# A change to a kernel

A Trainium2 kernel in raw Bass. Each change is traced through the code before it is run; then its result is given, and at the end why.

## The inputs

From the reference program:

~~~python
kernel_name = 'mk_gnn_resnorm_d4_gnn_r64_0cca1a'
~~~

The reference program's inputs, by name, type and shape:

~~~text
x: float32 [50000, 128]
src: int32 [25000]
dst: int32 [25000]
edge_type_9: int32 [25000]
edge_weight: float32 [25000]
L0_gnn_Wq: float32 [128, 128]
L0_gnn_bq: float32 [128]
L0_gnn_Wk: float32 [128, 128]
L0_gnn_bk: float32 [128]
L0_gnn_Wv: float32 [128, 128]
L0_gnn_bv: float32 [128]
L0_gnn_Ws: float32 [128, 128]
L0_gnn_bs: float32 [128]
L0_gnn_Wg: float32 [384, 1]
L0_gnn_bg: float32 [1]
L0_gnn_gamma: float32 [128]
L0_gnn_beta: float32 [128]
L0_gnn_alpha: float32 []
L1_gnn_pool_w: float32 [128, 128]
L1_gnn_pool_b: float32 [128]
L1_gnn_final_w: float32 [128, 256]
L1_gnn_final_b: float32 [128]
L2_gnn_W_msg: float32 [128, 128]
L2_gnn_b_msg: float32 [128]
L2_gnn_edge_embed: float32 [9, 128]
L2_gnn_W_ih: float32 [384, 128]
L2_gnn_W_hh: float32 [384, 128]
L2_gnn_b_ih: float32 [384]
L2_gnn_b_hh: float32 [384]
L3_gnn_W: float32 [2, 128, 128]
L3_gnn_att_src: float32 [2, 128]
L3_gnn_att_dst: float32 [2, 128]
L3_gnn_bias: float32 [2, 128]
L3_gnn_gamma: float32 [2, 128]
L3_gnn_beta: float32 [2, 128]
~~~

## The kernel

This version passes the check below. Parts that the changes do not touch are left out, as marked.

~~~python
from contextlib import ExitStack
import concourse.bass as bass
from concourse import mybir
F32 = mybir.dt.float32
BF16 = mybir.dt.bfloat16
I32 = mybir.dt.int32
ALU = mybir.AluOpType
ACT = mybir.ActivationFunctionType
P = 128
N_PASSES = 99
U = 8
BIG = 1e30
NO_ROW = 65536
PAD_DST = 60000
EPS = 1e-5
SLOPE = 0.2
class Step:
    def __init__(self, h, u):
        self.h, self.u = h, u
    def back(self, k):
        t = self.u - k
        return Step(self.h + t // U if t < 0 else self.h, t % U)
    @property
    def index(self):
        return self.h * U + self.u
    def exists(self, n):
        return not isinstance(self.h, int) or 0 <= self.index < n
class Signal:
    def __init__(self, sem, steps, before):
        self.sem, self.steps, self.before = sem, steps, before
    def at(self, step):
        return self.sem, step.h * U + (step.u + 1 + self.before)
    def end(self):
        return self.sem, self.before + self.steps
class DmaSignals:
    def __init__(self, sems, steps, dmas, before):
        self.sems, self.steps, self.unit, self.before = sems, steps, 16 * dmas, before
    def sem(self, step):
        return self.sems[step.u]
    def at(self, step):
        return self.sems[step.u], step.h * self.unit + (self.unit + self.before[step.u])
    def end(self):
        return [(s, self.before[u] + self.unit * ((self.steps - u + U - 1) // U)) for u, s in enumerate(self.sems)]
class Ring(list):
    def __getitem__(self, u):
        return list.__getitem__(self, u % len(self))
def run_steps(eng, n, lag, body, first=2):
    last = (n - 1) // U
    for j in range(first * U):
        body(Step(j // U, j % U))
    with eng.Fori(first, last) as h:
        for u in range(U):
            body(Step(h, u))
    for j in range(last * U, n + lag):
        body(Step(j // U, j % U))
def gnn_kernel(nc, x, src, dst, edge_type, edge_weight,
# ... lines 57 to 60 left out
    N, H = x.shape
    E = src.shape[0]
    HEADS = 4
    HEAD = H // HEADS
    TYPES = edge_embed.shape[0]
    L3 = W3.shape[0]
    EB = 512
    ET = EB // P
    EG = -(-E // EB)
    EPAD = EG * EB
    TILES = EPAD // P
    W0 = H + 2
    G = 4
    NB = -(-N // (G * P))
# ... lines 75 to 78 left out
    with ctx:
        def sb(name, shape, dt=F32):
            return ctx.enter_context(nc.sbuf_tensor(name, shape, dt))
        def ring(name, shape, depth, dt=F32):
            whole = sb(name, [shape[0], depth, *shape[1:]], dt)
            return Ring(whole[:, i] for i in range(depth))
        def sem(name):
            return ctx.enter_context(nc.semaphore(name))
        def dram(name, shape, dt=F32):
            return nc.dram_tensor(name, shape, dt, kind="Internal").ap()
# ... lines 89 to 97 left out
        psum = ctx.enter_context(nc.psum_tensor("psum", [P, 8, 512], F32))
# ... lines 99 to 105 left out
        one = sb("one", [P, P])
# ... lines 107 to 114 left out
        BQ, BK, BV, BS, BPOOL, WG, ASRC, ADST = 0, 1, 2, 3, 4, 5, 8, 10
# ... lines 116 to 155 left out
        def x_ring(kind):
            return x_in if kind == "n3" else x_deep
        n1 = ring("n1", [P, G, P], 4)
        n2 = ring("n2", [P, G, P], 4)
        n3 = ring("n3", [P, G, P], 2)
# ... lines 161 to 164 left out
        small = ring("small", [P, 16, G], 4)
        stats = ring("stats", [P, 2, G, 6], 2)
        mv = ring("mv", [P, 2, G, 2], 4)
        neg_mean = ring("neg_mean", [P, 2, G], 4)
        var_eps = ring("var_eps", [P, 2, G], 4)
# ... lines 170 to 189 left out
        NAMES = {
# ... lines 191 to 193 left out
            "e3": softmax_edges + "sloped h_projected",
            "n0": "turned copied product z gate gated mix stats mv scaled shifted act residual sum stats2 mv2 "
                  "moments rstd shift norm out",
            "n1": "turned copied product sum stats mv moments rstd shift out",
            "n2": "turned copied product gates rn npre n diff zd hn sum stats mv moments rstd shift out",
            "n3": "turned copied product sloped z top pair exp s0 s1 inv coef own xb y1 y2 stats mv moments rstd "
                  "shift norm scaled out",
        }
        DMAS = {
# ... lines 203 to 205 left out
            "e3": {"table": 2, "src": ET, "dst": ET, "scattered": ET},
            "n0": {"loaded": 2, "stored": 1}, "n1": {"loaded": 2, "stored": 1}, "n2": {"loaded": 2, "stored": 1},
            "n3": {"loaded": 2, "stored": 1},
        }
        passes = [("e0", 0), ("n0", 0), ("e1", 0), ("n1", 0), ("e2", 0), ("n2", 0)]
        for l in range(L3):
            passes += [("e3", l), ("n3", l)]
        sems, value = {}, {}
        def pass_signals(kind, turn):
            steps = EG if kind[0] == "e" else NB2 if kind == "n2" else NB
            names, dmas = NAMES[kind], dict(DMAS[kind])
            if kind == "n3" and turn == L3 - 1:
                names += " sum stats2 mv2 out2"
                dmas["res"] = 1
            powers = steps + {"n0": 5, "n1": 0, "n2": 1, "n3": 4}.get(kind, 0)
            found = {}
            for name in names.split():
                key = ("edge_" if kind[0] == "e" else "node_") + name
                if key not in sems:
                    sems[key], value[key] = sem(key), 0
                found[name] = Signal(sems[key], powers if name in ("moments", "rstd", "shift") else steps, value[key])
                value[key] += found[name].steps
            for name, n in dmas.items():
                key = ("edge_" if kind[0] == "e" else "node_") + name
                if key not in sems:
                    sems[key], value[key] = [sem(f"{key}{u}") for u in range(U)], [0] * U
                found[name] = DmaSignals(sems[key], steps, n, value[key])
                value[key] = [v for _, v in found[name].end()]
            return found
        LAG = {"n0": 6, "n1": 2, "n2": 3, "n3": 5}
        STORE = {"n0": 8, "n1": 5, "n2": 6, "n3": 8}
        S = {p: pass_signals(*p) for p in passes}
        PREP_LISTS, PREP_TABLE, PREP_TURNED, PREP_ALL = 1, 2, 3, 13
        N_WEIGHTS = 48
        x_of = {("e0", 0): x, ("n0", 0): (x, xa), ("e1", 0): xa, ("n1", 0): (xa, xb),
                ("e2", 0): xb, ("n2", 0): (xb, xa), ("e3", 0): xa, ("n3", 0): (xa, xb),
                ("e3", 1): xb, ("n3", 1): (xb, out)}
        def node_rows(a, step, g, nb, width):
            if isinstance(step.h, int):
                base = min(step.index * g * P, N - g * P)
            else:
                base = step.index * (g * P)
            flat = a.rearrange("n f -> (n f)")
            return flat[bass.ds(base * width, g * P * width)].rearrange("(p k) -> p k", p=P)
        def settled(eng):
            eng.sem_inc(s_settled, 1)
        block = ctx.enter_context(nc.Block())
        @block.sync
        def _(sp):
            n_w = [0]
            def load(to, frm):
                sp.dma_start(to, frm).then_inc(s_weights, 16)
                n_w[0] += 1
# ... lines 259 to 286 left out
            load(w_nat[:, HH:HH + 3, :], W_hh.rearrange("(c o) i -> o c i", c=3))
            load(w_nat[:, W3_T:W3_T + L3, :], W3.rearrange("l i o -> i l o"))
            for c, v in ((BQ, bq), (BK, bk), (BV, bv), (BS, bs), (BPOOL, pool_b)):
                load(cols[:, c:c + 1], v.unsqueeze(1))
            for c in range(3):
                load(cols[:, WG + c:WG + c + 1], Wg[c * P:(c + 1) * P, :])
            for l in range(L3):
                load(cols[:, ASRC + l:ASRC + l + 1], att_src[l].unsqueeze(1))
                load(cols[:, ADST + l:ADST + l + 1], att_dst[l].unsqueeze(1))
# ... lines 296 to 300 left out
            load(wide[:, BET0, :], beta0.partition_broadcast(P))
            for l in range(L3):
                load(wide[:, BIAS3 + l, :], bias3[l].partition_broadcast(P))
                load(wide[:, GAM3 + l, :], gamma3[l].partition_broadcast(P))
# ... lines 305 to 318 left out
                def body(step):
                    u = step.u
                    if step.back(4).exists(EG):
                        sp.wait_ge(*s["scattered"].at(step.back(4)))
                    settled(sp)
                    sp.dma_start(etab[u][:, :], edge_table[:, bass.ds(step.index * (4 * ET), 4 * ET)]
                                 ).then_inc(s["table"].sem(step), 16)
                    sp.dma_start(dstb[u][:, :], dst_pad[bass.ds(step.index * EB, EB + 1)].partition_broadcast(P)
                                 ).then_inc(s["table"].sem(step), 16)
                    if kind == "e2":
                        sp.dma_start(typeb[u][0:TYPES, :],
                                     type_pad[bass.ds(step.index * EB, EB)].partition_broadcast(TYPES)
                                     ).then_inc(s["table"].sem(step), 16)
                run_steps(sp, EG, 0, body)
            def node_moves(kind, turn):
# ... lines 334 to 342 left out
                def body(step):
                    if step.exists(nb):
                        u = step.u
                        if step.back(x_depth).exists(nb):
                            sp.wait_ge(*s[x_last].at(step.back(x_depth)))
                            settled(sp)
                        sp.dma_start(x_ring(kind)[u][:, 0:g, :].rearrange("p g f -> p (g f)"), node_rows(x_now, step, g, nb, H)
                                     ).then_inc(s["loaded"].sem(step), 16)
                        if step.back(4).exists(nb):
                            sp.wait_ge(*s[msg_last].at(step.back(4)))
                            settled(sp)
                        to = msg_in[u][:, 0:g, :] if w == W0 else msg_in[u][:, :, :].rearrange(
                            "p g f -> p (g f)")[:, 0:g * H]
                        if w == W0:
                            to = to.rearrange("p g f -> p (g f)")
                        sp.dma_start(to, node_rows(msgs, step, g, nb, w)).then_inc(s["loaded"].sem(step), 16)
                    late = step.back(3)
                    if out_sig == "out2" and late.exists(nb):
                        if late.back(4).exists(nb):
                            sp.wait_ge(*s["sum"].at(late.back(4)))
                            settled(sp)
                        sp.dma_start(x_res[late.u][:, :, :].rearrange("p g f -> p (g f)"),
                                     node_rows(xa, late, g, nb, H)).then_inc(s["res"].sem(late), 16)
                    done = step.back(STORE[kind])
                    if done.exists(nb):
                        sp.wait_ge(*s[out_sig].at(done))
                        if isinstance(done.h, int) and done.index == nb - 1:
                            sp.wait_ge(*s["stored"].at(done.back(1)))
                        settled(sp)
                        sp.dma_start(node_rows(x_new, done, g, nb, H),
                                     y_out[done.u][:, 0:g, :].rearrange("p g f -> p (g f)")
                                     ).then_inc(s["stored"].sem(done), 16)
# ... lines 375 to 380 left out
        def _(pool):
# ... lines 382 to 396 left out
            def edge_moves(kind, turn):
# ... lines 398 to 403 left out
                if kind != "e0":
                    before = passes[passes.index((kind, turn)) - 1]
                    for s_, v_ in S[before]["stored"].end():
                        pool.wait_ge(s_, v_)
                def body(step):
                    u = step.u
                    if step.exists(EG):
                        pool.wait_ge(*s["table"].at(step))
                        if step.back(4).exists(EG):
                            pool.wait_ge(*s["turned_src"].at(step.back(4)))
                        settled(pool)
                        for k in range(ET):
                            gp.indirect_dma_start(
                                out=x_src[u][:, k, :], out_offset=None, in_=x_now,
                                in_offset=bass.IndirectOffsetOnAxis(ap=etab[u][:, k:k + 1], axis=0),
                            ).then_inc(s["src"].sem(step), 16)
                        if kind in ("e0", "e3"):
                            if step.back(4).exists(EG):
                                pool.wait_ge(*s["turned_dst"].at(step.back(4)))
                            settled(pool)
                            for k in range(ET):
                                gp.indirect_dma_start(
                                    out=x_dst[u][:, k, :], out_offset=None, in_=x_now,
                                    in_offset=bass.IndirectOffsetOnAxis(ap=etab[u][:, ET + k:ET + k + 1], axis=0),
                                ).then_inc(s["dst"].sem(step), 16)
                    done = step.back(2)
                    if done.exists(EG):
                        pool.wait_ge(*s["copied"].at(done))
                        if kind == "e0" and isinstance(done.h, int) and done.index == 0:
                            pool.wait_ge(s_fill_att, 16 * 25)
                        settled(pool)
                        for k in range(ET):
                            rows_k = (row_out[done.u][:, k, :] if w == W0 else
                                      row_out[done.u][:, :, :].rearrange("p t f -> p (t f)")[:, k * H:(k + 1) * H])
                            gp.indirect_dma_start(
                                out=target,
                                out_offset=bass.IndirectOffsetOnAxis(ap=etab[done.u][:, 2 * ET + k:2 * ET + k + 1], axis=0),
                                in_=rows_k, in_offset=None, bounds_check=N - 1, oob_is_err=False,
                            ).then_inc(s["scattered"].sem(done), 16)
                run_steps(pool, EG, 2, body)
            def powers(s, step, first, second, nb, g):
                u = step.u
                one = step.back(first).exists(nb)
                two = second is not None and step.back(second).exists(nb)
                k = 1 if second is None else 2
                if one:
                    pool.wait_ge(*s["mv"].at(step.back(first)))
                if two:
                    pool.wait_ge(*s["mv2"].at(step.back(second)))
                settled(pool)
                gp.tensor_scalar(neg_mean[u][:, 0:k, 0:g], mv[u][:, 0:k, 0:g, 0], -1.0, None, ALU.mult)
                gp.tensor_scalar(var_eps[u][:, 0:k, 0:g], mv[u][:, 0:k, 0:g, 1], EPS, None, ALU.add
                                 ).then_inc(s["moments"].sem, 1)
                pool.wait_ge(*s["moments"].at(step))
                gp.tensor_tensor(rstd[u][:, 0:k, 0:g], var_eps[u][:, 0:k, 0:g], neg_half[:, 0:k, 0:g], ALU.pow
                                 ).then_inc(s["rstd"].sem, 1)
                pool.wait_ge(*s["rstd"].at(step))
                gp.tensor_tensor(shift[u][:, 0:k, 0:g], neg_mean[u][:, 0:k, 0:g], rstd[u][:, 0:k, 0:g], ALU.mult
                                 ).then_inc(s["shift"].sem, 1)
            def along(i):
                return wide[:, i, :].unsqueeze(1).broadcast_to([P, G, P])
            def node_0(turn):
                s = S["n0", 0]
                def body(step):
                    four, five = step.back(4), step.back(5)
                    if four.exists(NB):
                        pool.wait_ge(*s["norm"].at(four))
                        gp.tensor_tensor(n2[four.u], n2[four.u], along(GAM0), ALU.mult).then_inc(s["scaled"].sem, 1)
                    if five.exists(NB):
                        pool.wait_ge(*s["act"].at(five))
                        gp.tensor_tensor(n3[five.u % 2], n3[five.u % 2], x_deep[five.u], ALU.add
                                         ).then_inc(s["residual"].sem, 1)
                    powers(s, step, 2, 5, NB, G)
                pool.wait_ge(s_prep, PREP_ALL)
                run_steps(pool, NB, 5, body)
            def node_1(turn):
                s = S["n1", 0]
                run_steps(pool, NB, 0, lambda step: powers(s, step, 0, None, NB, G))
            def node_2(turn):
                s = S["n2", 0]
                def body(step):
                    one = step.back(1)
                    if one.exists(NB2):
                        pool.wait_ge(*s["n"].at(one))
                        pool.wait_ge(*s["diff"].at(one))
                        gp.tensor_tensor(n2[one.u][:, 0:G2, :], n2[one.u][:, 0:G2, :], x_deep[one.u][:, 0:G2, :], ALU.add
                                         ).then_inc(s["hn"].sem, 1)
                    powers(s, step, 1, None, NB2, G2)
                run_steps(pool, NB2, 1, body)
            def node_3(turn):
                s = S["n3", turn]
                final = turn == L3 - 1
                def body(step):
                    u = step.u
                    four = step.back(4)
                    if four.exists(NB):
                        pool.wait_ge(*s["norm"].at(four))
                        gp.tensor_tensor(n2[four.u], n2[four.u], along(GAM3 + turn), ALU.mult
                                         ).then_inc(s["scaled"].sem, 1)
                    if step.exists(NB):
                        pool.wait_ge(*s["loaded"].at(step))
                        gp.tensor_tensor(n1[u], x_in[u], along(BIAS3 + turn), ALU.add).then_inc(s["xb"].sem, 1)
                    powers(s, step, 2, 4 if final else None, NB, G)
                run_steps(pool, NB, 4, body)
            nodes = {"n0": node_0, "n1": node_1, "n2": node_2, "n3": node_3}
            for kind, turn in passes[:N_PASSES]:
                if kind[0] == "e":
                    edge_moves(kind, turn)
                else:
                    nodes[kind](turn)
        @block.tensor
        def _(pe):
            te = nc.tensor
# ... lines 517 to 528 left out
            te.matmul(banks[0][:, 0:1], wT[:, WS_T, :], gate_w[:, 0:1], start=True, stop=True)
            for l in range(L3):
                te.matmul(banks[0][:, 1 + l:2 + l], wT[:, W3_T + l, :], cols[:, ASRC + l:ASRC + l + 1],
                          start=True, stop=True)
                te.matmul(banks[0][:, 1 + L3 + l:2 + L3 + l], wT[:, W3_T + l, :], cols[:, ADST + l:ADST + l + 1],
                          start=True, stop=True)
            te.matmul(banks[0][:, 5:6], bs_wide[:, :], gate_w[:, 0:1], start=True, stop=True).then_inc(s_turned, 1)
            pe.wait_ge(s_prep, PREP_ALL)
            def turn_edges(s, step, turn, which, bank, rows_in, ready, s_ready):
                pe.wait_ge(*ready)
                if step.back(1).exists(EG):
                    pe.wait_ge(*s["copied_" + which].at(step.back(1)))
                for k in range(ET):
                    last = te.transpose(banks[bank][:, k * P:(k + 1) * P], rows_in[:, k, :], ident[:, :])
                last.then_inc(s_ready.sem, 1)
# ... lines 544 to 629 left out
            def node(kind, turn):
# ... lines 631 to 649 left out
                def products_of(now):
# ... lines 651 to 653 left out
                    if two.exists(nb):
                        pe.wait_ge(*s[{"n0": "gated", "n1": "sum", "n2": "npre", "n3": "own"}[kind]].at(two))
                    if kind == "n0":
                        te.matmul(banks[2 + d][:, :], ones_bf[:, :], split[:, 0, :], start=True, stop=True)
# ... lines 658 to 689 left out
                def body(step):
                    turn_rows(step)
                    if step.back(1).exists(nb):
                        products_of(step.back(1))
# ... lines 694 to 697 left out
        def _(act):
            sc = nc.scalar
            def fill(a, w, tile_, signal, j):
                v = a.rearrange("(p q) w -> p (q w)", p=80)
                act.dma_start(v[:, bass.ds(j * (25 * w), 25 * w)], tile_).then_inc(signal, 16)
# ... lines 703 to 707 left out
            def edge(kind, turn):
                s = S[kind, turn]
                def body(step):
                    d = step.u % 2
                    two, before = step.back(2), step.back(1)
                    last_step = isinstance(step.h, int) and step.index == EG - 1
                    if kind == "e0" and step.exists(EG) and (step.u % 2 == 1 or last_step):
                        fill(msg_rows, H, zeros_msg[:, :], s_fill_msg, step.h * (U // 2) + step.u // 2)
                    if step.exists(EG):
                        act.wait_ge(*s["turned_src"].at(step))
                        if two.exists(EG):
                            act.wait_ge(*s["h_projected" if kind == "e3" else "projected"].at(two))
                        sc.copy(srcT[d][:, :], banks[0][:, :]).then_inc(s["copied_src"].sem, 1)
                        if kind in ("e0", "e3"):
                            act.wait_ge(*s["turned_dst"].at(step))
                            sc.copy(dstT[d][:, :], banks[1][:, :]).then_inc(s["copied_dst"].sem, 1)
                        act.wait_ge(*s["projected"].at(step))
                        if kind == "e0":
                            if two.exists(EG):
                                act.wait_ge(*s["prod"].at(two))
                            sc.activation(e2[d][:, :], banks[2][:, :], ACT.Identity, bias=cols[:, BQ:BQ + 1]
                                          ).then_inc(s["q"].sem, 1)
                        elif kind == "e1":
                            if two.exists(EG):
                                act.wait_ge(*s["acc"].at(two))
                            sc.activation(e1[d][:, :], banks[2][:, :], ACT.Relu, bias=cols[:, BPOOL:BPOOL + 1]
                                          ).then_inc(s["act"].sem, 1)
                        elif kind == "e3":
                            if two.exists(EG):
                                act.wait_ge(*s["d1"].at(two))
                            sc.mul(e1[d][:, :], banks[5][:, :], SLOPE).then_inc(s["sloped"].sem, 1)
                    if before.exists(EG) and kind != "e0":
                        v = before.u
                        act.wait_ge(*s["rows"].at(before))
                        if before.back(4).exists(EG):
                            act.wait_ge(*s["scattered"].at(before.back(4)))
                        if kind == "e3":
                            last = sc.copy(row_out[v], row_banks[:, :, 0:W0])
                        else:
                            last = sc.copy(row_out[v][:, :, :].rearrange("p t f -> p (t f)")[:, 0:EB], banks[6][:, :])
                        last.then_inc(s["copied"].sem, 1)
                    if step.exists(EG) and kind in ("e0", "e3"):
                        act.wait_ge(*s["d1"].at(step))
                        act.wait_ge(*s["d0"].at(step))
                        if two.exists(EG):
                            act.wait_ge(*s["acc"].at(two))
                        sc.activation(expd[d][:, :, :], pair[d][:, :, :], ACT.Exp).then_inc(s["exp"].sem, 1)
                run_steps(act, EG, 1, body)
            def node(kind, turn):
                s = S[kind, turn]
                g, nb = (G2, NB2) if kind == "n2" else (G, NB)
                final = turn == L3 - 1
                def normalise(block, computed, v, to, stat, sig):
                    act.wait_ge(*s["shift"].at(computed))
                    c = computed.u
                    for k in range(g):
                        last = sc.activation(to[:, k, :], v[:, k, :], ACT.Identity,
                                             scale=rstd[c][:, stat, k:k + 1], bias=shift[c][:, stat, k:k + 1])
                    last.then_inc(s[sig].sem, 1)
                def turned_x(step):
                    act.wait_ge(*s["turned"].at(step))
                    if step.back(2).exists(nb):
                        act.wait_ge(*s["product"].at(step.back(2)))
                    sc.copy(xT[step.u % 2][:, :], banks[step.u % 2][:, :]).then_inc(s["copied"].sem, 1)
                def first_norm(step):
                    mid = step.back(3)
                    if mid.exists(nb):
                        if kind == "n3" and final and mid.back(4).exists(nb):
                            act.wait_ge(*s["out2"].at(mid.back(4)))
                        if kind == "n0" and mid.back(4).exists(nb):
                            act.wait_ge(*s["out"].at(mid.back(4)))
                        normalise(mid, step.back(1), n1[mid.u], n2[mid.u], 0, "norm")
                def last_norm(step):
                    end = step.back(LAG[kind])
                    if end.exists(nb):
                        if end.back(4).exists(nb):
                            act.wait_ge(*s["stored"].at(end.back(4)))
                        computed = {"n0": 1, "n1": 2, "n2": 2, "n3": 1}[kind]
                        normalise(end, step.back(computed), (n1 if kind == "n1" else n2)[end.u], y_out[end.u],
                                  1 if kind in ("n0", "n3") else 0, "out2" if kind == "n3" else "out")
                def body(step):
                    now = step.back(1)
                    u, d = now.u, now.u % 2
                    if kind == "n0":
                        if step.exists(nb):
                            turned_x(step)
                        if now.exists(nb):
                            act.wait_ge(*s["z"].at(now))
                            sc.activation(small[u][:, 1, :], small[u][:, 0, :], ACT.Sigmoid, bias=scal[:, 2:3]
                                          ).then_inc(s["gate"].sem, 1)
                        if now.exists(nb):
                            act.wait_ge(*s["gate"].at(now))
                            for k in range(g):
                                last = sc.activation(n1[u][:, k, :], banks[2 + d][:, k * P:(k + 1) * P], ACT.Copy,
                                                     scale=small[u][:, 1, k:k + 1])
                            last.then_inc(s["gated"].sem, 1)
                        first_norm(step)
                        last_norm(step)
                    elif kind == "n1":
                        if step.exists(nb):
                            turned_x(step)
                        last_norm(step)
                    elif kind == "n2":
                        if step.exists(nb):
                            turned_x(step)
                        if now.exists(nb):
                            act.wait_ge(*s["product"].at(now))
                            if now.back(2).exists(nb):
                                act.wait_ge(*s["zd"].at(now.back(2)))
                            sc.activation(gates[d].rearrange("p k a f -> p k (a f)"),
                                          psum[:, 2 + 2 * d:4 + 2 * d, H:3 * H], ACT.Sigmoid
                                          ).then_inc(s["gates"].sem, 1)
                            act.wait_ge(*s["npre"].at(now))
                            sc.activation(n2[u][:, 0:g, :], n1[u][:, 0:g, :], ACT.Tanh).then_inc(s["n"].sem, 1)
                        last_norm(step)
                    else:
                        if now.exists(nb):
                            act.wait_ge(*s["pair"].at(now))
                            sc.activation(small[u][:, 4:6, :], small[u][:, 2:4, :], ACT.Exp).then_inc(s["exp"].sem, 1)
                        if step.exists(nb):
                            turned_x(step)
                        first_norm(step)
                        if now.exists(nb):
                            act.wait_ge(*s["coef"].at(now))
                            if now.back(2).exists(nb):
                                act.wait_ge(*s["y2"].at(now.back(2)))
                            for k in range(g):
                                last = sc.activation(n3[d][:, k, :], banks[2 + d][:, k * P:(k + 1) * P], ACT.Copy,
                                                     scale=small[u][:, 14, k:k + 1])
                            last.then_inc(s["own"].sem, 1)
                        if final:
                            last_norm(step)
                run_steps(act, nb, 3 if kind == "n3" and not final else LAG[kind], body)
            for kind, turn in passes[:N_PASSES]:
                (edge if kind[0] == "e" else node)(kind, turn)
        @block.vector
        def _(dve):
            ve = nc.vector
            prep = [0]
            def step_done(ins, at=None):
                prep[0] += 1
                ins.then_inc(s_prep, 1)
                dve.wait_ge(s_prep, prep[0])
                assert at is None or prep[0] == at, prep[0]
            ve.memset(rows[:, 2:4, :], 0.0).then_inc(s_const, 1)
            ve.memset(ones_bf[:, :], 1.0)
# ... lines 854 to 859 left out
            for u in range(4):
                ve.memset(mv[u], 1.0)
            ve.memset(gate_heads[:, :], 0.0)
            ve.memset(head_first[:, :], 0.0)
# ... lines 864 to 871 left out
            def linked(ins):
                chain[0] += 1
                ins.then_inc(s_list_steps, 1)
                dve.wait_ge(s_list_steps, chain[0])
# ... lines 876 to 878 left out
            for p, i in halves:
                linked(ve.tensor_tensor(lists_f[p, 2, i, :], lists_f[p, 1, i, :], lists_f[p, 2, i, :], ALU.is_equal))
                linked(ve.scalar_tensor_tensor(lists_f[p, 2, i, :], lists_f[p, 2, i, :], float(NO_ROW),
                                               lists_f[p, 1, i, :], ALU.mult, ALU.add))
                linked(ve.tensor_scalar(lists_f[p, 1, i, :], lists_f[p, 1, i, :], float(N - 1), None, ALU.min))
            step_done(ve.memset(one[:, :], 1.0), PREP_LISTS)
            dve.wait_ge(s_turned, 1)
# ... lines 886 to 921 left out
            def edge(kind, turn):
# ... lines 923 to 938 left out
                def body(step):
# ... lines 940 to 1034 left out
                        dve.wait_ge(*s["acc"].at(before))
                    ve.tensor_tensor_scan(acc[d][:, :], expd[d][:, 0, :], (e1 if kind == "e0" else e2)[d][:, :],
                                          0.0 if first else acc[o][:, EB - 1:EB], ALU.mult, ALU.add
                                          ).then_inc(s["acc"].sem, 1)
                run_steps(dve, EG, 1 if kind == "e0" else 0, body)
            def row_stats(block, v, stat, g, sig):
                for k in range(g):
                    last = ve.bn_stats(stats[block.u % 2][:, stat, k, :], v[:, k, :])
                last.then_inc(sig.sem, 1)
            def moments(block, step, stat, g, stats_sig, sig):
                dve.wait_ge(*stats_sig.at(block))
                settled(dve)
                for k in range(g):
                    last = ve.bn_aggr(mv[step.u][:, stat, k, :], stats[block.u % 2][:, stat, k, :])
                last.then_inc(sig.sem, 1)
            def along(i):
                return wide[:, i, :].unsqueeze(1).broadcast_to([P, G, P])
            def node_0(turn):
                s = S["n0", 0]
                def body(step):
                    two, four, five = step.back(2), step.back(4), step.back(5)
                    if two.exists(NB):
                        dve.wait_ge(*s["gated"].at(two))
                        ve.tensor_tensor(n1[two.u], n1[two.u], msg_in[two.u][:, :, 0:H], ALU.add
                                         ).then_inc(s["mix"].sem, 1)
                    if two.exists(NB):
                        dve.wait_ge(*s["mix"].at(two))
                        row_stats(two, n1[two.u], 0, G, s["stats"])
                    if four.exists(NB):
                        dve.wait_ge(*s["scaled"].at(four))
                        ve.tensor_tensor(n2[four.u], n2[four.u], along(BET0), ALU.add).then_inc(s["shifted"].sem, 1)
                    if two.exists(NB):
                        moments(two, step, 0, G, s["stats"], s["mv"])
                    if five.exists(NB):
                        dve.wait_ge(*s["residual"].at(five))
                        ve.scalar_tensor_tensor(n2[five.u], n2[five.u], 0.0, n3[five.u % 2],
                                                ALU.max, ALU.add).then_inc(s["sum"].sem, 1)
                    if four.exists(NB):
                        dve.wait_ge(*s["shifted"].at(four))
                        if four.back(2).exists(NB):
                            dve.wait_ge(*s["sum"].at(four.back(2)))
                        ve.tensor_scalar(n3[four.u % 2], n2[four.u], 0.0, scal[:, 0:1], ALU.min, ALU.mult
                                         ).then_inc(s["act"].sem, 1)
                    if five.exists(NB):
                        dve.wait_ge(*s["sum"].at(five))
                        row_stats(five, n2[five.u], 1, G, s["stats2"])
                        moments(five, step, 1, G, s["stats2"], s["mv2"])
                    if step.exists(NB):
                        dve.wait_ge(*s["loaded"].at(step))
                        dve.wait_ge(*s["product"].at(step))
                        ve.tensor_tensor(small[step.u][:, 0, :], banks[4 + step.u % 2][:, 0:G],
                                         msg_in[step.u][:, :, H], ALU.add).then_inc(s["z"].sem, 1)
                run_steps(dve, NB, 5, body)
            def node_1(turn):
                s = S["n1", 0]
                def body(step):
                    u, d = step.u, step.u % 2
                    dve.wait_ge(*s["product"].at(step))
                    if step.back(4).exists(NB):
                        dve.wait_ge(*s["out"].at(step.back(4)))
                    ve.scalar_tensor_tensor(n1[u].rearrange("p g f -> p (g f)"), banks[2 + d], 0.0,
                                            x_deep[u].rearrange("p g f -> p (g f)"), ALU.max, ALU.add
                                            ).then_inc(s["sum"].sem, 1)
                    dve.wait_ge(*s["sum"].at(step))
                    row_stats(step, n1[u], 0, G, s["stats"])
                    moments(step, step, 0, G, s["stats"], s["mv"])
                run_steps(dve, NB, 0, body)
            def node_2(turn):
                s = S["n2", 0]
                g = G2
                def body(step):
                    u, d = step.u, step.u % 2
                    if step.exists(NB2):
                        gate_banks = psum[:, 2 + 2 * d:4 + 2 * d, :]
                        dve.wait_ge(*s["gates"].at(step))
                        ve.tensor_tensor(n1[u][:, 0:g, :], gates[d][:, :, 0, :], gate_banks[:, :, 3 * H:4 * H], ALU.mult
                                         ).then_inc(s["rn"].sem, 1)
                        dve.wait_ge(*s["rn"].at(step))
                        ve.tensor_tensor(n1[u][:, 0:g, :], n1[u][:, 0:g, :], gate_banks[:, :, 0:H], ALU.add
                                         ).then_inc(s["npre"].sem, 1)
                    one = step.back(1)
                    if one.exists(NB2):
                        v, e = one.u, one.u % 2
                        dve.wait_ge(*s["n"].at(one))
                        ve.tensor_tensor(n3[e][:, 0:g, :], x_deep[v][:, 0:g, :], n2[v][:, 0:g, :], ALU.subtract
                                         ).then_inc(s["diff"].sem, 1)
                        dve.wait_ge(*s["diff"].at(one))
                        ve.tensor_tensor(n3[e][:, 0:g, :], n3[e][:, 0:g, :], gates[e][:, :, 1, :], ALU.mult
                                         ).then_inc(s["zd"].sem, 1)
                        dve.wait_ge(*s["zd"].at(one))
                        dve.wait_ge(*s["hn"].at(one))
                        ve.tensor_tensor(n2[v][:, 0:g, :], n2[v][:, 0:g, :], n3[e][:, 0:g, :], ALU.add
                                         ).then_inc(s["sum"].sem, 1)
                        dve.wait_ge(*s["sum"].at(one))
                        row_stats(one, n2[v], 0, g, s["stats"])
                        moments(one, step, 0, g, s["stats"], s["mv"])
                run_steps(dve, NB2, 1, body)
            def node_3(turn):
                s = S["n3", turn]
                final = turn == L3 - 1
                def body(step):
                    one, two, four = (step.back(k) for k in (1, 2, 4))
                    sm1, sm, dots = small[one.u], small[step.u], banks[4 + step.u % 2][:, 0:G]
                    edge_top = msg_in[step.u][:, :, H + 1]
                    if two.exists(NB):
                        dve.wait_ge(*s["own"].at(two))
                        dve.wait_ge(*s["y1"].at(two))
                        ve.tensor_tensor(n1[two.u], n1[two.u], n3[two.u % 2], ALU.add).then_inc(s["y2"].sem, 1)
                    if one.exists(NB):
                        dve.wait_ge(*s["exp"].at(one))
                        ve.tensor_tensor(sm1[:, 6, :], sm1[:, 4, :], msg_in[one.u][:, :, H], ALU.mult
                                         ).then_inc(s["s0"].sem, 1)
                    if two.exists(NB):
                        dve.wait_ge(*s["y2"].at(two))
                        row_stats(two, n1[two.u], 0, G, s["stats"])
                    if one.exists(NB):
                        dve.wait_ge(*s["s0"].at(one))
                        ve.tensor_tensor(sm1[:, 7, :], sm1[:, 6, :], sm1[:, 5, :], ALU.add).then_inc(s["s1"].sem, 1)
                    if four.exists(NB):
                        dve.wait_ge(*s["scaled"].at(four))
                        if not final and four.back(4).exists(NB):
                            dve.wait_ge(*s["stored"].at(four.back(4)))
                        ve.tensor_tensor(n2[four.u] if final else y_out[four.u], n2[four.u], along(BET3 + turn),
                                         ALU.add).then_inc(s["out"].sem, 1)
                    if one.exists(NB):
                        dve.wait_ge(*s["s1"].at(one))
                        ve.reciprocal(sm1[:, 12, :], sm1[:, 7, :]).then_inc(s["inv"].sem, 1)
                    if two.exists(NB):
                        moments(two, step, 0, G, s["stats"], s["mv"])
                    if one.exists(NB):
                        dve.wait_ge(*s["inv"].at(one))
                        ve.tensor_tensor(sm1[:, 13, :], sm1[:, 4, :], sm1[:, 12, :], ALU.mult)
                        ve.tensor_tensor(sm1[:, 14, :], sm1[:, 5, :], sm1[:, 12, :], ALU.mult
                                         ).then_inc(s["coef"].sem, 1)
                    if step.exists(NB):
                        dve.wait_ge(*s["loaded"].at(step))
                        dve.wait_ge(*s["product"].at(step))
                        ve.tensor_scalar(sm[:, 15, :], dots, SLOPE, None, ALU.mult).then_inc(s["sloped"].sem, 1)
                    if final and four.exists(NB):
                        dve.wait_ge(*s["res"].at(four))
                        dve.wait_ge(*s["out"].at(four))
                        ve.tensor_tensor(n2[four.u], n2[four.u], x_res[four.u], ALU.add).then_inc(s["sum"].sem, 1)
                    if step.exists(NB):
                        dve.wait_ge(*s["sloped"].at(step))
                        ve.tensor_tensor(sm[:, 0, :], sm[:, 15, :], dots, ALU.max).then_inc(s["z"].sem, 1)
                    def message(tiles):
                        for k in tiles:
                            last = ve.scalar_tensor_tensor(n1[one.u][:, k, :], msg_in[one.u][:, k, 0:H],
                                                           sm1[:, 13, k:k + 1], n1[one.u][:, k, :],
                                                           ALU.mult, ALU.add)
                        return last
# ... lines 1186 to 1190 left out
                        dve.wait_ge(*s["z"].at(step))
                        ve.tensor_tensor(sm[:, 1, :], sm[:, 0, :], edge_top, ALU.max).then_inc(s["top"].sem, 1)
                    if one.exists(NB):
                        message(range(G // 2, G)).then_inc(s["y1"].sem, 1)
                    if step.exists(NB):
                        dve.wait_ge(*s["top"].at(step))
                        ve.tensor_tensor(sm[:, 2, :], edge_top, sm[:, 1, :], ALU.subtract)
                        ve.tensor_tensor(sm[:, 3, :], sm[:, 0, :], sm[:, 1, :], ALU.subtract
                                         ).then_inc(s["pair"].sem, 1)
                    if final and four.exists(NB):
                        dve.wait_ge(*s["sum"].at(four))
                        row_stats(four, n2[four.u], 1, G, s["stats2"])
                        moments(four, step, 1, G, s["stats2"], s["mv2"])
                run_steps(dve, NB, 4, body)
            nodes = {"n0": node_0, "n1": node_1, "n2": node_2, "n3": node_3}
            for kind, turn in passes[:N_PASSES]:
                if kind[0] == "e":
                    edge(kind, turn)
                else:
                    nodes[kind](turn)
_INS = ['x', 'src', 'dst', 'edge_type_9', 'edge_weight',
        'L0_gnn_Wq', 'L0_gnn_bq', 'L0_gnn_Wk', 'L0_gnn_bk', 'L0_gnn_Wv', 'L0_gnn_bv', 'L0_gnn_Ws', 'L0_gnn_bs',
        'L0_gnn_Wg', 'L0_gnn_bg', 'L0_gnn_gamma', 'L0_gnn_beta', 'L0_gnn_alpha',
# ... lines 1214 to 1216 left out
def kernel(**inputs):
# ... lines 1218 to 1223 left out
    for name in _INS:
        a = np.ascontiguousarray(inputs[name])
        arrays[f"in_{name}"] = a
        args.append(nc.dram_tensor(f"in_{name}", a.shape, _mybir.dt.from_np(a.dtype), kind="ExternalInput").ap())
    out = nc.dram_tensor("out_x", inputs["x"].shape, _mybir.dt.float32, kind="ExternalOutput").ap()
# ... lines 1229 to 1232 left out
~~~

## The check

Each version is built for the chip and then run in the instruction-level simulator with its race detector on. The run must end, and the outputs must be finite and agree with the reference within bounds. A version can fail by a data race, a semaphore race, a deadlock, NaN or inf, wrong values, a read of memory that it has not written, or a refusal by the build. The simulator fills memory that was never written with NaN and refuses most reads of bytes that still belong to an earlier tile.

## Change 1, to the kernel above

~~~diff
--- before.py
+++ after.py
@@ -217,7 +217,7 @@
             if kind == "n3" and turn == L3 - 1:
                 names += " sum stats2 mv2 out2"
                 dmas["res"] = 1
-            powers = steps + {"n0": 5, "n1": 0, "n2": 1, "n3": 4}.get(kind, 0)
+            powers = steps + {"n0": 6, "n1": 0, "n2": 1, "n3": 5 if turn == L3 - 1 else 4}.get(kind, 0)
             found = {}
             for name in names.split():
                 key = ("edge_" if kind[0] == "e" else "node_") + name
@@ -232,8 +232,8 @@
                 found[name] = DmaSignals(sems[key], steps, n, value[key])
                 value[key] = [v for _, v in found[name].end()]
             return found
-        LAG = {"n0": 6, "n1": 2, "n2": 3, "n3": 5}
-        STORE = {"n0": 8, "n1": 5, "n2": 6, "n3": 8}
+        LAG = {"n0": 7, "n1": 2, "n2": 3, "n3": 6}
+        STORE = {"n0": 9, "n1": 5, "n2": 6, "n3": 9}
         S = {p: pass_signals(*p) for p in passes}
         PREP_LISTS, PREP_TABLE, PREP_TURNED, PREP_ALL = 1, 2, 3, 13
         N_WEIGHTS = 48
@@ -473,9 +473,9 @@
                         pool.wait_ge(*s["act"].at(five))
                         gp.tensor_tensor(n3[five.u % 2], n3[five.u % 2], x_deep[five.u], ALU.add
                                          ).then_inc(s["residual"].sem, 1)
-                    powers(s, step, 2, 5, NB, G)
+                    powers(s, step, 2, 6, NB, G)
                 pool.wait_ge(s_prep, PREP_ALL)
-                run_steps(pool, NB, 5, body)
+                run_steps(pool, NB, 6, body)
             def node_1(turn):
                 s = S["n1", 0]
                 run_steps(pool, NB, 0, lambda step: powers(s, step, 0, None, NB, G))
@@ -503,8 +503,8 @@
                     if step.exists(NB):
                         pool.wait_ge(*s["loaded"].at(step))
                         gp.tensor_tensor(n1[u], x_in[u], along(BIAS3 + turn), ALU.add).then_inc(s["xb"].sem, 1)
-                    powers(s, step, 2, 4 if final else None, NB, G)
-                run_steps(pool, NB, 4, body)
+                    powers(s, step, 2, 5 if final else None, NB, G)
+                run_steps(pool, NB, 5 if final else 4, body)
             nodes = {"n0": node_0, "n1": node_1, "n2": node_2, "n3": node_3}
             for kind, turn in passes[:N_PASSES]:
                 if kind[0] == "e":
@@ -801,8 +801,8 @@
                                 last = sc.activation(n1[u][:, k, :], banks[2 + d][:, k * P:(k + 1) * P], ACT.Copy,
                                                      scale=small[u][:, 1, k:k + 1])
                             last.then_inc(s["gated"].sem, 1)
+                        last_norm(step)
                         first_norm(step)
-                        last_norm(step)
                     elif kind == "n1":
                         if step.exists(nb):
                             turned_x(step)
@@ -821,11 +821,11 @@
                             sc.activation(n2[u][:, 0:g, :], n1[u][:, 0:g, :], ACT.Tanh).then_inc(s["n"].sem, 1)
                         last_norm(step)
                     else:
+                        if step.exists(nb):
+                            turned_x(step)
                         if now.exists(nb):
                             act.wait_ge(*s["pair"].at(now))
                             sc.activation(small[u][:, 4:6, :], small[u][:, 2:4, :], ACT.Exp).then_inc(s["exp"].sem, 1)
-                        if step.exists(nb):
-                            turned_x(step)
                         first_norm(step)
                         if now.exists(nb):
                             act.wait_ge(*s["coef"].at(now))
@@ -1041,8 +1041,10 @@
                 for k in range(g):
                     last = ve.bn_stats(stats[block.u % 2][:, stat, k, :], v[:, k, :])
                 last.then_inc(sig.sem, 1)
-            def moments(block, step, stat, g, stats_sig, sig):
+            def moments(s, block, step, stat, g, stats_sig, sig):
                 dve.wait_ge(*stats_sig.at(block))
+                if step.back(4).exists(step.back(4).index + 1):
+                    dve.wait_ge(*s["moments"].at(step.back(4)))
                 settled(dve)
                 for k in range(g):
                     last = ve.bn_aggr(mv[step.u][:, stat, k, :], stats[block.u % 2][:, stat, k, :])
@@ -1052,19 +1054,24 @@
             def node_0(turn):
                 s = S["n0", 0]
                 def body(step):
-                    two, four, five = step.back(2), step.back(4), step.back(5)
+                    two, four, five, six = (step.back(k) for k in (2, 4, 5, 6))
                     if two.exists(NB):
                         dve.wait_ge(*s["gated"].at(two))
                         ve.tensor_tensor(n1[two.u], n1[two.u], msg_in[two.u][:, :, 0:H], ALU.add
                                          ).then_inc(s["mix"].sem, 1)
+                    if six.exists(NB):
+                        dve.wait_ge(*s["sum"].at(six))
+                        row_stats(six, n2[six.u], 1, G, s["stats2"])
                     if two.exists(NB):
                         dve.wait_ge(*s["mix"].at(two))
                         row_stats(two, n1[two.u], 0, G, s["stats"])
+                    if six.exists(NB):
+                        moments(s, six, step, 1, G, s["stats2"], s["mv2"])
+                    if two.exists(NB):
+                        moments(s, two, step, 0, G, s["stats"], s["mv"])
                     if four.exists(NB):
                         dve.wait_ge(*s["scaled"].at(four))
                         ve.tensor_tensor(n2[four.u], n2[four.u], along(BET0), ALU.add).then_inc(s["shifted"].sem, 1)
-                    if two.exists(NB):
-                        moments(two, step, 0, G, s["stats"], s["mv"])
                     if five.exists(NB):
                         dve.wait_ge(*s["residual"].at(five))
                         ve.scalar_tensor_tensor(n2[five.u], n2[five.u], 0.0, n3[five.u % 2],
@@ -1075,16 +1082,12 @@
                             dve.wait_ge(*s["sum"].at(four.back(2)))
                         ve.tensor_scalar(n3[four.u % 2], n2[four.u], 0.0, scal[:, 0:1], ALU.min, ALU.mult
                                          ).then_inc(s["act"].sem, 1)
-                    if five.exists(NB):
-                        dve.wait_ge(*s["sum"].at(five))
-                        row_stats(five, n2[five.u], 1, G, s["stats2"])
-                        moments(five, step, 1, G, s["stats2"], s["mv2"])
                     if step.exists(NB):
                         dve.wait_ge(*s["loaded"].at(step))
                         dve.wait_ge(*s["product"].at(step))
                         ve.tensor_tensor(small[step.u][:, 0, :], banks[4 + step.u % 2][:, 0:G],
                                          msg_in[step.u][:, :, H], ALU.add).then_inc(s["z"].sem, 1)
-                run_steps(dve, NB, 5, body)
+                run_steps(dve, NB, 6, body)
             def node_1(turn):
                 s = S["n1", 0]
                 def body(step):
@@ -1097,7 +1100,7 @@
                                             ).then_inc(s["sum"].sem, 1)
                     dve.wait_ge(*s["sum"].at(step))
                     row_stats(step, n1[u], 0, G, s["stats"])
-                    moments(step, step, 0, G, s["stats"], s["mv"])
+                    moments(s, step, step, 0, G, s["stats"], s["mv"])
                 run_steps(dve, NB, 0, body)
             def node_2(turn):
                 s = S["n2", 0]
@@ -1127,13 +1130,13 @@
                                          ).then_inc(s["sum"].sem, 1)
                         dve.wait_ge(*s["sum"].at(one))
                         row_stats(one, n2[v], 0, g, s["stats"])
-                        moments(one, step, 0, g, s["stats"], s["mv"])
+                        moments(s, one, step, 0, g, s["stats"], s["mv"])
                 run_steps(dve, NB2, 1, body)
             def node_3(turn):
                 s = S["n3", turn]
                 final = turn == L3 - 1
                 def body(step):
-                    one, two, four = (step.back(k) for k in (1, 2, 4))
+                    one, two, four, five = (step.back(k) for k in (1, 2, 4, 5))
                     sm1, sm, dots = small[one.u], small[step.u], banks[4 + step.u % 2][:, 0:G]
                     edge_top = msg_in[step.u][:, :, H + 1]
                     if two.exists(NB):
@@ -1144,12 +1147,19 @@
                         dve.wait_ge(*s["exp"].at(one))
                         ve.tensor_tensor(sm1[:, 6, :], sm1[:, 4, :], msg_in[one.u][:, :, H], ALU.mult
                                          ).then_inc(s["s0"].sem, 1)
+                    if final and five.exists(NB):
+                        dve.wait_ge(*s["sum"].at(five))
+                        row_stats(five, n2[five.u], 1, G, s["stats2"])
                     if two.exists(NB):
                         dve.wait_ge(*s["y2"].at(two))
                         row_stats(two, n1[two.u], 0, G, s["stats"])
                     if one.exists(NB):
                         dve.wait_ge(*s["s0"].at(one))
                         ve.tensor_tensor(sm1[:, 7, :], sm1[:, 6, :], sm1[:, 5, :], ALU.add).then_inc(s["s1"].sem, 1)
+                    if final and five.exists(NB):
+                        moments(s, five, step, 1, G, s["stats2"], s["mv2"])
+                    if two.exists(NB):
+                        moments(s, two, step, 0, G, s["stats"], s["mv"])
                     if four.exists(NB):
                         dve.wait_ge(*s["scaled"].at(four))
                         if not final and four.back(4).exists(NB):
@@ -1159,8 +1169,6 @@
                     if one.exists(NB):
                         dve.wait_ge(*s["s1"].at(one))
                         ve.reciprocal(sm1[:, 12, :], sm1[:, 7, :]).then_inc(s["inv"].sem, 1)
-                    if two.exists(NB):
-                        moments(two, step, 0, G, s["stats"], s["mv"])
                     if one.exists(NB):
                         dve.wait_ge(*s["inv"].at(one))
                         ve.tensor_tensor(sm1[:, 13, :], sm1[:, 4, :], sm1[:, 12, :], ALU.mult)
@@ -1197,11 +1205,7 @@
                         ve.tensor_tensor(sm[:, 2, :], edge_top, sm[:, 1, :], ALU.subtract)
                         ve.tensor_tensor(sm[:, 3, :], sm[:, 0, :], sm[:, 1, :], ALU.subtract
                                          ).then_inc(s["pair"].sem, 1)
-                    if final and four.exists(NB):
-                        dve.wait_ge(*s["sum"].at(four))
-                        row_stats(four, n2[four.u], 1, G, s["stats2"])
-                        moments(four, step, 1, G, s["stats2"], s["mv2"])
-                run_steps(dve, NB, 4, body)
+                run_steps(dve, NB, 5 if final else 4, body)
             nodes = {"n0": node_0, "n1": node_1, "n2": node_2, "n3": node_3}
             for kind, turn in passes[:N_PASSES]:
                 if kind[0] == "e":
~~~

### Trace

1. The diff, in order.
- `powers`: count n0 +6, n3 +5 on the final turn, else +4. Touches the values of `moments`, `rstd`, `shift`.
- `LAG` n0 7, n3 6; `STORE` n0 9, n3 9. Moves `last_norm` and the SP stores.
- Pool n0: second power lag 6, tail 6. Pool n3: second lag 5, tail 5 on the final turn.
- ACT n0: `last_norm` before `first_norm`. ACT n3: `turned_x` before the `pair` wait and `exp`.
- DVE `moments` takes `s` and waits for `moments` of step-4. Touches `mv`.
- DVE n0: second statistics move to block `six`, and both aggregates go before `shifted`; tail 6. n1, n2: new argument only.
- DVE n3: second statistics move to `five`, aggregates go before `out`; tail 5 on the final turn.

2. Counts. Pool n0 runs steps 0..NB+5, one increment each of `moments`, `rstd`, `shift`: NB+6, matching `powers`. Final n3 runs 0..NB+4, giving NB+5. Non-final n3 runs 0..NB+3, giving NB+4. n1 gives NB and n2 gives NB2+1, unchanged. `stats2` and `mv2` are signalled once per existing block, so NB. Every later pass's `before` is consistent.

3. Which power does each norm read? In n0, block 0's `mv2` is produced in DVE step 6, `powers` uses it in pool step 6, and `last_norm` runs in ACT step 7 with `step.back(1)` = 6. Block 20: DVE 26, pool 26, ACT 27. Block NB-1: pool NB+5, ACT NB+6, and the ACT tail of 7 ends at NB+6. In final n3, block 0 uses 5, 5, 6, and block NB-1 uses pool NB+4 and ACT NB+5. First norms keep step b+2 and ACT b+3. Slots and values agree.

4. `mv` has four slots. Before, the first aggregate came after the `scaled` wait, which implied that old pool reads were done. Is that order lost? `moments` now has `dve.wait_ge(*s["moments"].at(step.back(4)))`. At DVE step 6, slot 2 is rewritten; the wait needs before+3, which pool step 2 supplies with its `var_eps` instruction, the second reader of slot 2. GPSIMD cores run each instruction share in order, and that increment joins all cores, so the preceding `neg_mean` read is also over. The guard `exists(index + 1)` is false for a negative integer index and true in the register loop, where the step is at least 16. Steps 0..3 have no wait, but earlier passes are drained through `stored`, which the next edge pass's pool awaits; for n3 turn 0, pool itself waits for `moments` of its two trailing powers before it issues the e3 gathers, and DVE's next node pass follows data scattered afterwards. Closed for `mv`.

5. Partial steps. At pool step 3 of n0, `powers` reads statistic 1 of slot 3 without an `mv2` wait. The first DVE write of statistic 1 there is at step 7, after `moments` of 3. The bytes hold 1.0 from `ve.memset(mv[u], 1.0)`. Pool step NB+5 reads statistic 0 of a slot last written at NB+1, already awaited by pool. No NaN there.

6. `rstd` and `shift`: their depth is in left-out lines; with four slots as for `mv`, pool step s overwrites what ACT step s-3 reads. Pool first awaits `norm` of s-4, issued in ACT step s-1. The new n0 step NB+5 has no norm wait of its own; its slot was read in ACT step NB+2 by `last_norm(NB-5)` and `first_norm(NB-1)`. Pool awaited `norm(NB-1)` at NB+3, and `last_norm` now precedes it in ACT's strict FIFO. Final n3 step NB+4 needs ACT step NB+1, earlier still. Closed, and the swap in ACT is what helps the n0 tail.

7. `n2` reuse. n0 block 4 is normed at ACT step 7 into slot 0 and waits for `out(0)`. `last_norm(0)` is also at step 7, now issued first, so no self-deadlock. In final n3, norm of block 4 at step 7 waits for `out2(0)`, issued at step 6. Statistics of block 0 read `n2[0]` at DVE 6 or 5, before `mv2` and so before the output norm. In non-final n3, norm at ACT step s overwrites block s-7, whose `out` read is DVE step s-3; `shift(s-1)` needs DVE step s-1's `mv`. Ordered.

8. `stats` has two slots by block parity and separate halves per statistic. `six` and `two` have equal parity but write halves 1 and 0. Each aggregate awaits its own statistics signal, which the Trainium skill asks for on a same-engine read after write. A half is rewritten two steps later, after its aggregate in queue order and after pool awaited that aggregate's signal.

9. Deadlock in n0. DVE step s needs `gated(s-2)` from ACT s-1, `sum(s-6)` from DVE s-1, `moments(s-4)` from pool s-4, then `scaled(s-4)`, which pool issues before `powers(s)`. ACT s-1 needs `shift(s-2)`, hence DVE s-2. Pool's `residual(s-5)` needs `act` of DVE s-1. All point backward, and `powers(s)` waits for aggregates placed before later DVE work.

10. Does the later store close a cycle? `last_norm(e)` waits for `stored(e-4)`, issued at SP step e+5 in both n0 and final n3. SP first loads block e+5, which needs message use of e+1, in DVE step e+3 or earlier by the visible uses; ACT is at e+7 or e+6. In non-final n3, DVE step b+4 waits for `stored(b-4)`, at SP step b+5. Its load needs messages of b+1, whose last use `y1` is in DVE step b+2. Open enough. `msg_last`, `x_last` and SP's tail are in left-out lines; the visible consumers are the basis.

11. n3 ACT swap. `turned_x(s)` needs PE turning s and `product(s-2)`; neither needs `exp(s-1)`. The old order made `copied(s)` imply `pair(s-1)`. Could PE overwrite the dots bank of s-2? The printed PE wait is `own(two)`: `own(s-2)` follows ACT's `pair(s-2)` wait, after both dots reads. Closed on that line.

12. Final n3 cycle: DVE step s awaits `exp(s-1)`, ACT step s, which needs `pair(s-1)` from DVE s-1. Then ACT's norm needs `shift(s-1)`, and `coef(s-1)` comes in DVE s after `scaled(s-4)`, from norm in ACT s-1. No cycle. In the register loop the deepest back is 9+0 for stores and 7+4 for outputs, below 16.

13. Weighing: no fault found. The riskiest access is the earlier `bn_aggr` into `mv`, closed by the new wait on `moments` of step-4; second is n0's `n2` reuse, closed by `last_norm` ahead of `first_norm`. The remaining doubt lies in the left-out SP lines. The forecast is a pass.

Verdict before the run: it passes the check (chance of passing: 88 in 100).

### Result

The version passed the check.

## Why change 1 passed

A near version failed with a data race:

~~~text
RaceCondition: Single-core race (core 0)
WRITE(mv) without proper synchronization with prior op READ(mv) which is Pool instruction #604, but this WRITE is only synchronized with Pool instructions through #15.
Prior Instruction I-4357 :  PL TensorScalarPtr out=[dt.float32@neg_mean_set:[[32, 128], [1, 8]]] in=[dt.float32@mv_set:[[64, 128], [2, 8]], -1] op0=AluOpType.mult reverse0=False op1=AluOpType.bypass reverse1=False apply_transpose=False is_tensor_scalar_addr=False is_scalar_tensor_tensor=False is_tensor_tensor_scan=False negate_second_output=False 
[cut]
~~~

From that version to this one (the hunks that bear on the fault; 3 others are left out):

~~~diff
--- before.py
+++ after.py
@@ -1042,6 +1042,8 @@
                     last = ve.bn_stats(stats[block.u % 2][:, stat, k, :], v[:, k, :])
                 last.then_inc(sig.sem, 1)
-            def moments(block, step, stat, g, stats_sig, sig):
+            def moments(s, block, step, stat, g, stats_sig, sig):
                 dve.wait_ge(*stats_sig.at(block))
+                if step.back(4).exists(step.back(4).index + 1):
+                    dve.wait_ge(*s["moments"].at(step.back(4)))
                 settled(dve)
                 for k in range(g):
@@ -1065,7 +1067,7 @@
                         row_stats(two, n1[two.u], 0, G, s["stats"])
                     if six.exists(NB):
-                        moments(six, step, 1, G, s["stats2"], s["mv2"])
+                        moments(s, six, step, 1, G, s["stats2"], s["mv2"])
                     if two.exists(NB):
-                        moments(two, step, 0, G, s["stats"], s["mv"])
+                        moments(s, two, step, 0, G, s["stats"], s["mv"])
                     if four.exists(NB):
                         dve.wait_ge(*s["scaled"].at(four))
~~~

The easiest break is the n0 aggregate into `mv`, which has four slots. Earlier, DVE step 4 waited for `scaled` of block 0 before `moments`. Pool issues that in its step 4, after `powers` of steps 0 to 3. The change puts `moments` ahead of that wait, so the write to slot 0 lost its order against Pool step 0's reads.

Now `dve.wait_ge(*s["moments"].at(step.back(4)))` restores it. At step 4 it asks for before+1, which Pool step 0's `var_eps` instruction supplies after `neg_mean`. By the skill page, completion joins all eight cores, and each core takes its shares in order.

In the printed hunks (3 are left out), the near version lacks only this wait and its `s` argument. Its message names a write of `mv` against the Pool read for `neg_mean`. The `[2, 8]` pattern means k=2 and G=4, so n0 or the final n3. Likely it is n0, Pool step 0 against DVE step 4. From step 5 the previous step's `scaled` wait already covers the read.

The rule, an overwrite must be ordered after the earlier read, comes from the message. Pool step 0's powers are never used, since block 0's norm takes those of step 2. Wrong data on a chip is therefore unlikely (not run).

The trace in hindsight. The forecast was right. Step 4 decided it, with the right cause and the right line. It took step 6 and slot 2 as its sample. The case that needs the new wait is step 4 and slot 0.

Step 8 is false in "after pool awaited that aggregate's signal" for n0 block 0. Block 2's `row_stats` runs in DVE step 4 before the first `scaled` wait; what orders it after block 0's aggregate there is DVE's own wait for `mix` of block 2, an instruction issued after that aggregate. The same clause is unsupported for n1: when DVE step b rewrites the statistics slot of block b-2, the printed waits reach `out` of block b-4 and `moments` of step b-5, and none shows that pool has awaited `mv` of block b-2. What holds there is again DVE's own wait, for `sum` of block b, an instruction issued after that aggregate.

Step 11 rests on the left-out definition of `two` in `products_of`. Step 10 left `msg_last`, `x_last` and the SP tail open, and step 6 the depth of `rstd` and `shift`. The pass settles these for the simulated shape, not for the chip.

To carry over. When a write into a ring slot moves ahead of a wait for another purpose, check whether that wait also ordered the slot's earlier readers. Test the first reuse of the slot, since later steps may be covered by the previous step's wait.
